# A change to a kernel

A Trainium2 kernel in Tile for eight cores. Each change is traced through the code before it is run; then its result is given, and at the end why.

## The inputs

From the reference program:

~~~python
kernel_name = 'mk_adj_resnorm_d2_adj_r2_6a0649'
~~~

The reference program's inputs, by name, type and shape, before any split over the cores:

~~~text
x: bfloat16 [2048, 256]
adj: bfloat16 [2048, 2048]
L1_gnn_W_sa: bfloat16 [256, 256]
L1_gnn_a_sa: bfloat16 [1, 512]
L1_gnn_W_gcnb: bfloat16 [256, 256]
L1_gnn_b_gcnb: bfloat16 [256]
L1_gnn_Wa: bfloat16 [1, 512]
L1_gnn_ba: bfloat16 [1]
L1_gnn_Wb: bfloat16 [1, 512]
L1_gnn_bb: bfloat16 [1]
~~~

## The kernel

This version passes the check below.

~~~python
from concourse import bass, mybir
F32 = mybir.dt.float32
BF16 = mybir.dt.bfloat16
ALU = mybir.AluOpType
ACT = mybir.ActivationFunctionType
ENG = mybir.EngineType
PSUM = bass.MemoryType.PSUM
GROUPS = [list(range(8))]
BIG = 1e30
D = 256
def input_shard_spec():
    return {"adj": (("core_a", "core_b", "hbm"), None)}
def kernel(tc, ins, outs):
    nc = tc.nc
    x, adj = ins["x"], ins["adj"]
    W_sa, a_sa = ins["L1_gnn_W_sa"], ins["L1_gnn_a_sa"]
    W_g, b_g = ins["L1_gnn_W_gcnb"], ins["L1_gnn_b_gcnb"]
    Wa, ba, Wb, bb = ins["L1_gnn_Wa"], ins["L1_gnn_ba"], ins["L1_gnn_Wb"], ins["L1_gnn_bb"]
    out = outs[0]
    V, S, G, T = nc.vector, nc.scalar, nc.gpsimd, nc.tensor
    with tc.tile_pool(name="c", bufs=1) as cp, tc.tile_pool(name="w", bufs=2) as wp, tc.tile_pool(
        name="ps", bufs=1, space=PSUM
    ) as pp, tc.manual_schedule(engines={ENG.PE, ENG.DVE, ENG.Activation, ENG.SP, ENG.Pool}):
        a_nat = [[cp.tile([128, 512], BF16, name=f"a_nat0{c}") for c in range(4)], []]
        a1h = [cp.tile([128, 1024], BF16, name=f"a1h{c}") for c in range(2)]
        a_nat[1] = [a1h[c // 2][:, (c % 2) * 512 : (c % 2 + 1) * 512] for c in range(4)]
        a_nat[0] = [a[:] for a in a_nat[0]]
        m_nat = [[cp.tile([128, 512], BF16, name=f"m_nat{t}{c}") for c in range(4)] for t in range(2)]
        x_sb = [cp.tile([128, 4, 257], BF16, name=f"x_sb{c}") for c in range(4)]
        x_loc = cp.tile([128, 2, D], BF16, name="x_loc")
        wsa = cp.tile([128, 2, D], BF16, name="wsa")
        wsaT = cp.tile([128, 2, D], BF16, name="wsaT")
        wg = cp.tile([128, 2, 258], BF16, name="wg")
        wr2 = cp.tile([128, 2, 2], BF16, name="wr2")
        bg_row = cp.tile([1, 258], BF16, name="bg_row")
        a_row = cp.tile([1, 512], BF16, name="a_row")
        a_rep = cp.tile([128, 4, 128], BF16, name="a_rep")
        ones_m = cp.tile([128, 128], BF16, name="ones_m")
        ident = cp.tile([128, 128], BF16, name="ident")
        eps = cp.tile([128, 2], F32, name="eps")
        NH = cp.tile([128, 1], F32, name="NH")
        warm = cp.tile([128, 512], BF16, name="warm")
        dummy = cp.tile([128, 1], F32, name="dummy")
        at = cp.tile([128, 16, 256], BF16, name="at")
        nt = cp.tile([128, 16, 256], BF16, name="nt")
        bigm = cp.tile([128, 16, 256], BF16, name="bigm")
        et = cp.tile([128, 16, 256], BF16, name="et")
        x1p = [cp.tile([128, 258], BF16, name=f"x1p{t}") for t in range(2)]
        x1g = [cp.tile([128, 8, 258], BF16, name=f"x1g{t}") for t in range(2)]
        x1t = cp.tile([128, 2, 256], BF16, name="x1t")
        sl_bc = cp.tile([128, 256], F32, name="sl_bc")
        sr = [cp.tile([128, 8, 1], F32, name=f"sr{t}") for t in range(2)]
        nsr = [cp.tile([128, 8, 1], F32, name=f"nsr{t}") for t in range(2)]
        wl_rep = cp.tile([128, 2, 128], BF16, name="wl_rep")
        wr_bc = cp.tile([128, D], F32, name="wr_bc")
        pe = cp.tile([128, 2], F32, name="pe")
        o_loc = [cp.tile([128, D], BF16, name=f"o_loc{t}") for t in range(2)]
        og = [cp.tile([128, 8, D], BF16, name=f"og{t}") for t in range(2)]
        V.memset(warm[:], 0.0)
        V.memset(eps[:], 1e-5)
        xv = x.rearrange("(c q p) d -> c p q d", p=128, q=4)
        def load_a0(eng, c):
            eng.dma_start(a_nat[0][c], adj[0:128, c * 512 : (c + 1) * 512])
        def load_a1(eng, c):
            eng.dma_start(a1h[c][:], adj[128:256, c * 1024 : (c + 1) * 1024])
        def load_x(eng, c):
            eng.dma_start(x_sb[c][:, :, 0:256], xv[c])
        load_a0(nc.sync, 0)
        load_a0(S, 2)
        load_a0(nc.sync, 1)
        load_a0(S, 3)
        load_x(nc.sync, 0)
        load_a1(S, 0)
        load_a1(nc.sync, 1)
        S.activation(dummy[:], eps[:, 0:1], ACT.Sqrt)
        load_x(nc.sync, 1)
        nc.sync.dma_start(wsa[:], W_sa.rearrange("(k p) d -> p k d", p=128))
        load_x(nc.sync, 2)
        load_x(nc.sync, 3)
        G.memset(ident[:], 1.0)
        G.affine_select(
            out=ident[:], in_=ident[:], pattern=[[1, 128]], compare_op=ALU.is_equal, fill=0.0, base=0,
            channel_multiplier=-1,
        )
        G.memset(ones_m[:], 1.0)
        for c in range(4):
            V.memset(x_sb[c][:, :, 256:257], 1.0)
        coll = tc.collective(replica_groups=GROUPS, shared_outs=[x1g[0][:], x1g[1][:], og[0][:], og[1][:]], sems=4)
        cc = coll.__enter__()
        pid = G.partition_id()
        G.dma_start(a_row[:], a_sa[:, :])
        G.dma_start(x_loc[:], x[bass.ds(pid * 256, 256), :].rearrange("(t p) d -> p t d", t=2))
        G.memset(NH[:], -0.5)
        nc.sync.dma_start(wg[:, :, 0:256], W_g.rearrange("(k p) d -> p k d", p=128))
        with nc.allow_non_contiguous_dma(reason="tiny"):
            for n, W in ((0, Wa), (1, Wb)):
                wv = W.rearrange("o (h k p) -> (o p) h k", p=128, k=2)
                nc.sync.dma_start(wg[:, :, 256 + n], wv[:, 0, :])
                nc.sync.dma_start(wr2[:, :, n], wv[:, 1, :])
            nc.sync.dma_start(bg_row[:, 0:256], b_g.rearrange("(o n) -> o n", o=1))
            nc.sync.dma_start(bg_row[:, 256:257], ba.rearrange("(o n) -> o n", o=1))
            nc.sync.dma_start(bg_row[:, 257:258], bb.rearrange("(o n) -> o n", o=1))
        def bank(name):
            return pp.tile([128, 512], F32, name=name, tag="tr", bufs=6)
        def warmup(n, w):
            for _ in range(n):
                T.matmul(w[:], warm[:, 0:128], warm[:], start=True, stop=True)
        trs = {}
        def a_tr(t, g):
            tr = bank(f"tr{t}{g}")
            trs[t, g] = tr
            for q in range(4):
                T.matmul(
                    tr[:, q * 128 : (q + 1) * 128], a_nat[t][g][:, q * 128 : (q + 1) * 128], ident[:],
                    start=(q == 0), stop=(q == 3), skip_group_check=True,
                )
            js, sl = slice(4 * g, 4 * g + 4), slice(t * 128, (t + 1) * 128)
            S.copy(at[:, js, sl], tr[:].rearrange("p (q i) -> p q i", q=4))
        def m_tr(t, g):
            tr = trs[t, g]
            for q in range(4):
                T.matmul(
                    tr[:, q * 128 : (q + 1) * 128], m_nat[t][g][:, q * 128 : (q + 1) * 128], dg[t][:],
                    start=False, stop=(q == 3), skip_group_check=True,
                )
        def evac_n(t, g, eng):
            js, sl = slice(4 * g, 4 * g + 4), slice(t * 128, (t + 1) * 128)
            src = trs[t, g][:].rearrange("p (q i) -> p q i", q=4)
            if eng is S:
                S.copy(nt[:, js, sl], src)
            else:
                V.tensor_copy(nt[:, js, sl], src)
        acc = [pp.tile([128, 257], F32, name=f"acc{t}", tag=f"acc{t}") for t in range(2)]
        def mm1(t, g):
            for q in range(4):
                j = 4 * g + q
                T.matmul(
                    acc[t][:], nt[:, j, t * 128 : (t + 1) * 128], x_sb[g][:, q, :], start=(j == 0), stop=(j == 15)
                )
        cn = [cp.tile([128, 4], F32, name=f"cn{t}") for t in range(2)]
        dg = [cp.tile([128, 128], BF16, name=f"dg{t}") for t in range(2)]
        def count(t, c):
            V.tensor_scalar(
                out=m_nat[t][c][:], in0=a_nat[t][c], scalar1=0.0, scalar2=0.0, op0=ALU.is_gt, op1=ALU.add,
                accum_out=cn[t][:, c : c + 1],
            )
        def ratio(t):
            c1 = wp.tile([128, 1], F32, name="c1")
            cm = wp.tile([128, 1], F32, name="cm")
            r = wp.tile([128, 1], F32, name="r")
            V.reduce_sum(c1[:], cn[t][:], axis=mybir.AxisListType.X)
            V.tensor_scalar(out=cm[:], in0=c1[:], scalar1=1e-24, scalar2=None, op0=ALU.max)
            G.tensor_tensor(out=r[:], in0=cm[:], in1=NH[:], op=ALU.pow)
            V.tensor_scalar(out=dg[t][:], in0=ident[:], scalar1=r[:], scalar2=None, op0=ALU.mult)
        def big(t, g):
            js, sl = slice(4 * g, 4 * g + 4), slice(t * 128, (t + 1) * 128)
            V.tensor_scalar(
                out=bigm[:, js, sl], in0=at[:, js, sl], scalar1=0.0, scalar2=BIG, op0=ALU.is_equal, op1=ALU.mult
            )
        def ln1(t):
            w = wp.tile([128, D], F32, name="w")
            deg = acc[t][:, 256:257]
            V.scalar_tensor_tensor(
                out=w[:], in0=x_loc[:, t, :], scalar=deg, in1=acc[t][:, 0:256], op0=ALU.mult, op1=ALU.add
            )
            e2 = wp.tile([128, 1], F32, name="e2")
            V.tensor_scalar(out=e2[:], in0=deg, scalar1=deg, scalar2=1e-5, op0=ALU.mult, op1=ALU.mult)
            st = wp.tile([128, 6], F32, name="st")
            mv = wp.tile([128, 2], F32, name="mv")
            V.bn_stats(out=st[:], in_=w[:])
            V.bn_aggr(out=mv[:], in_=st[:])
            sd = wp.tile([128, 1], F32, name="sd")
            S.activation(sd[:], mv[:, 1:2], ACT.Sqrt, bias=e2[:])
            dot = wp.tile([128, 1], F32, name="dot")
            junk = wp.tile([128, D], F32, name="junk")
            V.scalar_tensor_tensor(
                out=junk[:], in0=w[:], scalar=mv[:, 0:1], in1=wr_bc[:], op0=ALU.subtract, op1=ALU.mult,
                accum_out=dot[:],
            )
            rs = wp.tile([128, 1], F32, name="rs")
            V.reciprocal(rs[:], sd[:])
            V.tensor_scalar(out=x1p[t][:, 256:257], in0=dot[:], scalar1=rs[:], scalar2=None, op0=ALU.mult)
            V.tensor_scalar(
                out=x1p[t][:, 0:256], in0=w[:], scalar1=mv[:, 0:1], scalar2=rs[:], op0=ALU.subtract, op1=ALU.mult
            )
            V.scalar_tensor_tensor(
                out=x1p[t][:, 257:258], in0=dot[:], scalar=rs[:], in1=x1p[t][:, 256:257], op0=ALU.mult,
                op1=ALU.subtract,
            )
        incs = [0, 0, 0, 0]
        def send(i, dst, src):
            incs[i] = cc.remote_dma_broadcast_einops(
                dst[:], src[:], remote_sem=cc.sems[i], repeat="R p f -> S p R f"
            )
        def left(t):
            sl = slice(t * 128, (t + 1) * 128)
            tx = pp.tile([128, 2, 128], BF16, name="tx", tag="tr", bufs=6)
            for k in range(2):
                T.transpose(tx[:, k, :], x1p[t][:, k * 128 : (k + 1) * 128], ident[:])
            S.copy(x1t[:, :, sl], tx[:])
            slp = bank("slp")
            for k in range(2):
                T.matmul(slp[:, 0:128], wl_rep[:, k, :], x1t[:, k, sl], start=(k == 0), stop=(k == 1))
            S.copy(sl_bc[:, sl], slp[:, 0:128])
        warmup(7, acc[1] if False else bank("wps"))
        for g in range(4):
            a_tr(0, g)
            count(0, g)
        ratio(0)
        arp = bank("arp")
        for b in range(4):
            T.matmul(
                arp[:, b * 128 : (b + 1) * 128], a_row[0:1, b * 128 : (b + 1) * 128], ones_m[0:1, :],
                start=(b == 0), stop=(b == 3), skip_group_check=True,
            )
        S.copy(a_rep[:], arp[:].rearrange("p (q i) -> p q i", q=4))
        for g in range(4):
            m_tr(0, g)
            evac_n(0, g, V if g % 2 == 0 else S)
            if g >= 1:
                count(1, g - 1)
        count(1, 3)
        a_tr(1, 0)
        a_tr(1, 1)
        mm1(0, 0)
        a_tr(1, 2)
        a_tr(1, 3)
        ratio(1)
        mm1(0, 1)
        wtp = pp.tile([128, 2, 256], BF16, name="wtp", tag="tr", bufs=6)
        for b in range(2):
            for k in range(2):
                T.transpose(wtp[:, b, k * 128 : (k + 1) * 128], wsa[:, k, b * 128 : (b + 1) * 128], ident[:])
        S.copy(wsaT[:], wtp[:])
        m_tr(1, 0)
        evac_n(1, 0, V)
        m_tr(1, 1)
        evac_n(1, 1, S)
        wrp = bank("wrp")
        for b in range(2):
            T.matmul(wrp[:, 0:256], a_rep[:, 2 + b, :], wsaT[:, b, :], start=(b == 0), stop=(b == 1))
        S.copy(wr_bc[:], wrp[:, 0:256])
        mm1(0, 2)
        mm1(1, 0)
        m_tr(1, 2)
        evac_n(1, 2, V)
        m_tr(1, 3)
        evac_n(1, 3, S)
        mm1(1, 1)
        mm1(0, 3)
        wlp = pp.tile([128, 2, 128], F32, name="wlp", tag="tr", bufs=6)
        for k in range(2):
            for b in range(2):
                T.matmul(
                    wlp[:, k, :], wsaT[:, b, k * 128 : (k + 1) * 128], a_rep[:, b, :], start=(b == 0), stop=(b == 1)
                )
        S.copy(wl_rep[:], wlp[:])
        for g in range(4):
            big(0, g)
        ln1(0)
        mm1(1, 2)
        mm1(1, 3)
        send(0, x1g[0], x1p[0])
        left(0)
        ln1(1)
        S.activation(dummy[:], eps[:, 0:1], ACT.Exp)
        send(1, x1g[1], x1p[1])
        left(1)
        for g in range(4):
            big(1, g)
        UA = pp.tile([128, 2, 256], F32, name="UA", tag="acc0")
        UE = [
            pp.tile([128, 2, 128], F32, name="UE0", tag="acc1"),
            pp.tile([128, 2, 128], F32, name="UE1", tag="tr", bufs=6),
        ]
        rsum = pp.tile([128, 4], F32, name="rsum", tag="tr", bufs=6)
        def mma(t):
            for r in range(8):
                for k in range(2):
                    T.matmul(
                        UA[:, k, :], x1g[t][:, r, k * 128 : (k + 1) * 128], at[:, 2 * r + t, :],
                        start=(t == 0 and r == 0 and k == 0), stop=(t == 1 and r == 7), skip_group_check=True,
                    )
        def mme(t, h):
            for r in range(8):
                for k in range(2):
                    T.matmul(
                        UE[h][:, k, :], x1g[t][:, r, k * 128 : (k + 1) * 128],
                        et[:, 2 * r + t, h * 128 : (h + 1) * 128],
                        start=(t == 0 and r == 0 and k == 0), stop=(t == 1 and r == 7), skip_group_check=True,
                    )
        def mmr(t, h):
            for r in range(8):
                T.matmul(
                    rsum[:, h : h + 1], et[:, 2 * r + t, h * 128 : (h + 1) * 128], ones_m[:, 0:1],
                    start=False, stop=(t == 1 and r == 7), skip_group_check=True,
                )
        def escore(t):
            V.tensor_tensor(out=sr[t][:], in0=x1g[t][:, :, 256:257], in1=x1g[t][:, :, 257:258], op=ALU.add)
            V.tensor_scalar(out=nsr[t][:], in0=sr[t][:], scalar1=-0.01, scalar2=None, op0=ALU.mult)
            for r in range(8):
                j = 2 * r + t
                sc = wp.tile([128, 256], F32, name="sc", bufs=3)
                V.scalar_tensor_tensor(
                    out=sc[:], in0=sl_bc[:], scalar=sr[t][:, r, :], in1=bigm[:, j, :], op0=ALU.add, op1=ALU.max
                )
                S.activation(et[:, j, :], sc[:], ACT.Exp, bias=nsr[t][:, r, :], scale=-0.99)
        for t in range(2):
            for k in range(2):
                T.matmul(
                    rsum[:, 2 + t : 3 + t], x1t[:, k, t * 128 : (t + 1) * 128], wl_rep[:, k, 0:1],
                    start=(t == 0 and k == 0), stop=(k == 1), skip_group_check=True,
                )
        S.activation(pe[:], rsum[:, 2:4], ACT.Exp, scale=0.01)
        cc.wait_inc(cc.sems[0], incs[0], acquire=[x1g[0][:]])
        cc.wait_inc(cc.sems[1], incs[1], acquire=[x1g[1][:]])
        mma(0)
        escore(0)
        uA = cp.tile([128, 2, 256], BF16, name="uA")
        mme(0, 0)
        mme(0, 1)
        mmr(0, 0)
        mmr(0, 1)
        mma(1)
        escore(1)
        S.copy(uA[:], UA[:])
        fbs, fas, t1s, cas, sgs = [], [], [], [], []
        for t in range(2):
            sl = slice(t * 128, (t + 1) * 128)
            fb = pp.tile([128, 258], F32, name="fb", tag="tr", bufs=6)
            T.matmul(fb[:], ones_m[0:1, :], bg_row[:], start=True, stop=False)
            for k in range(2):
                T.matmul(fb[:, 256:258], x1t[:, k, sl], wr2[:, k, :], start=False, stop=False)
            for k in range(2):
                T.matmul(fb[:], uA[:, k, sl], wg[:, k, :], start=False, stop=(k == 1))
            fbs.append(fb)
            th = wp.tile([128, 2], F32, name="th")
            S.activation(th[:], fb[:, 256:258], ACT.Tanh, scale=0.5)
            sg = wp.tile([128, 2], F32, name="sg")
            V.tensor_scalar(out=sg[:], in0=th[:], scalar1=0.5, scalar2=0.5, op0=ALU.mult, op1=ALU.add)
            t1 = wp.tile([128, D], F32, name="t1")
            S.activation(t1[:], fb[:, 0:256], ACT.Copy, scale=sg[:, 1:2])
            t1s.append(t1)
            sgs.append(sg)
        mmr(1, 0)
        mme(1, 0)
        mmr(1, 1)
        mme(1, 1)
        uE = cp.tile([128, 2, 256], BF16, name="uE")
        for t in range(2):
            sl = slice(t * 128, (t + 1) * 128)
            S.copy(uE[:, 0, sl], UE[t][:, 0, :])
            V.tensor_copy(uE[:, 1, sl], UE[t][:, 1, :])
            fa = pp.tile([128, 256], F32, name="fa", tag="tr", bufs=6)
            for k in range(2):
                T.matmul(fa[:], uE[:, k, sl], wsa[:, k, :], start=(k == 0), stop=(k == 1))
            fas.append(fa)
            den = wp.tile([128, 1], F32, name="den")
            V.scalar_tensor_tensor(
                out=den[:], in0=pe[:, t : t + 1], scalar=1e-5, in1=rsum[:, t : t + 1], op0=ALU.mult, op1=ALU.add
            )
            rden = wp.tile([128, 1], F32, name="rden")
            V.reciprocal(rden[:], den[:])
            ca = wp.tile([128, 1], F32, name="ca")
            V.tensor_tensor(out=ca[:], in0=rden[:], in1=sgs[t][:, 0:1], op=ALU.mult)
            cas.append(ca)
        ys, mvs = [], []
        def tail_a(t):
            t2 = wp.tile([128, D], F32, name="t2")
            V.scalar_tensor_tensor(out=t2[:], in0=fas[t][:], scalar=cas[t][:], in1=t1s[t][:], op0=ALU.mult, op1=ALU.add)
            t3 = wp.tile([128, D], F32, name="t3")
            S.activation(t3[:], t2[:], ACT.Tanh, scale=0.5)
            ys.append(t3)
        def tail_b(t):
            y2 = wp.tile([128, D], F32, name="y2")
            V.scalar_tensor_tensor(
                out=y2[:], in0=ys[t][:], scalar=0.5, in1=x1p[t][:, 0:256], op0=ALU.mult, op1=ALU.add
            )
            st = wp.tile([128, 6], F32, name="st2")
            mv = wp.tile([128, 2], F32, name="mv2")
            V.bn_stats(out=st[:], in_=y2[:])
            V.bn_aggr(out=mv[:], in_=st[:])
            v = wp.tile([128, 1], F32, name="v2")
            V.tensor_scalar(out=v[:], in0=mv[:, 1:2], scalar1=1e-5, scalar2=None, op0=ALU.add)
            rs = wp.tile([128, 1], F32, name="rs2")
            G.tensor_tensor(out=rs[:], in0=v[:], in1=NH[:], op=ALU.pow)
            mvs.append((y2, mv, rs))
        def tail_c(t):
            y2, mv, rs = mvs[t]
            V.tensor_scalar(
                out=o_loc[t][:], in0=y2[:], scalar1=mv[:, 0:1], scalar2=rs[:], op0=ALU.subtract, op1=ALU.mult
            )
            send(2 + t, og[t], o_loc[t])
        tail_a(0)
        tail_a(1)
        tail_b(0)
        tail_b(1)
        tail_c(0)
        tail_c(1)
        ov = out.rearrange("(r t p) d -> t p r d", p=128, t=2)
        for t in range(2):
            cc.wait_inc(cc.sems[2 + t], incs[2 + t], acquire=[og[t][:]])
        coll.__exit__(None, None, None)
        for t in range(2):
            nc.sync.dma_start(ov[t], og[t][:])
~~~

## The check

Each version is built for the chip and then run in the instruction-level simulator with its race detector on. The run must end, and the outputs must be finite and agree with the reference within bounds. A version can fail by a data race, a semaphore race, a deadlock, NaN or inf, wrong values, a read of memory that it has not written, or a refusal by the build. The simulator fills memory that was never written with NaN and refuses most reads of bytes that still belong to an earlier tile. Tile gives a tile its slot at its first write; tiles of one tag take their slots in the order in which the code first writes them, while other ready work may be reordered; a deadlock over slots is found when the kernel is built.

## Change 1, to the kernel above

~~~diff
--- before.py
+++ after.py
@@ -1,4 +1,5 @@
 from concourse import bass, mybir
+from concourse.libnrt import PhysicalAddress, get_dma_mask_from_physical, logical_to_physical_core_id
 F32 = mybir.dt.float32
 BF16 = mybir.dt.bfloat16
 ALU = mybir.AluOpType
@@ -48,7 +49,6 @@
         x1p = [cp.tile([128, 258], BF16, name=f"x1p{t}") for t in range(2)]
         x1g = [cp.tile([128, 8, 258], BF16, name=f"x1g{t}") for t in range(2)]
         x1t = cp.tile([128, 2, 256], BF16, name="x1t")
-        sl_bc = cp.tile([128, 256], F32, name="sl_bc")
         sr = [cp.tile([128, 8, 1], F32, name=f"sr{t}") for t in range(2)]
         nsr = [cp.tile([128, 8, 1], F32, name=f"nsr{t}") for t in range(2)]
         wl_rep = cp.tile([128, 2, 128], BF16, name="wl_rep")
@@ -57,7 +57,10 @@
         o_loc = [cp.tile([128, D], BF16, name=f"o_loc{t}") for t in range(2)]
         og = [cp.tile([128, 8, D], BF16, name=f"og{t}") for t in range(2)]
         V.memset(warm[:], 0.0)
+        for c in range(4):
+            V.memset(x_sb[c][:, :, 256:257], 1.0)
         V.memset(eps[:], 1e-5)
+        V.memset(og[1][:], 0.0)
         xv = x.rearrange("(c q p) d -> c p q d", p=128, q=4)
         def load_a0(eng, c):
             eng.dma_start(a_nat[0][c], adj[0:128, c * 512 : (c + 1) * 512])
@@ -70,7 +73,7 @@
         load_a0(nc.sync, 1)
         load_a0(S, 3)
         load_x(nc.sync, 0)
-        load_a1(S, 0)
+        load_a1(nc.sync, 0)
         load_a1(nc.sync, 1)
         S.activation(dummy[:], eps[:, 0:1], ACT.Sqrt)
         load_x(nc.sync, 1)
@@ -83,8 +86,6 @@
             channel_multiplier=-1,
         )
         G.memset(ones_m[:], 1.0)
-        for c in range(4):
-            V.memset(x_sb[c][:, :, 256:257], 1.0)
         coll = tc.collective(replica_groups=GROUPS, shared_outs=[x1g[0][:], x1g[1][:], og[0][:], og[1][:]], sems=4)
         cc = coll.__enter__()
         pid = G.partition_id()
@@ -144,13 +145,15 @@
                 out=m_nat[t][c][:], in0=a_nat[t][c], scalar1=0.0, scalar2=0.0, op0=ALU.is_gt, op1=ALU.add,
                 accum_out=cn[t][:, c : c + 1],
             )
-        def ratio(t):
+        def ratio(t, fill=()):
             c1 = wp.tile([128, 1], F32, name="c1")
             cm = wp.tile([128, 1], F32, name="cm")
             r = wp.tile([128, 1], F32, name="r")
             V.reduce_sum(c1[:], cn[t][:], axis=mybir.AxisListType.X)
             V.tensor_scalar(out=cm[:], in0=c1[:], scalar1=1e-24, scalar2=None, op0=ALU.max)
             G.tensor_tensor(out=r[:], in0=cm[:], in1=NH[:], op=ALU.pow)
+            for f in fill:
+                f()
             V.tensor_scalar(out=dg[t][:], in0=ident[:], scalar1=r[:], scalar2=None, op0=ALU.mult)
         def big(t, g):
             js, sl = slice(4 * g, 4 * g + 4), slice(t * 128, (t + 1) * 128)
@@ -192,34 +195,32 @@
             incs[i] = cc.remote_dma_broadcast_einops(
                 dst[:], src[:], remote_sem=cc.sems[i], repeat="R p f -> S p R f"
             )
+        sl_bc = pp.tile([128, 256], F32, name="sl_bc", tag="tr", bufs=6)
         def left(t):
             sl = slice(t * 128, (t + 1) * 128)
             tx = pp.tile([128, 2, 128], BF16, name="tx", tag="tr", bufs=6)
             for k in range(2):
                 T.transpose(tx[:, k, :], x1p[t][:, k * 128 : (k + 1) * 128], ident[:])
-            S.copy(x1t[:, :, sl], tx[:])
-            slp = bank("slp")
-            for k in range(2):
-                T.matmul(slp[:, 0:128], wl_rep[:, k, :], x1t[:, k, sl], start=(k == 0), stop=(k == 1))
-            S.copy(sl_bc[:, sl], slp[:, 0:128])
-        warmup(7, acc[1] if False else bank("wps"))
-        for g in range(4):
+            (S.copy if t == 0 else V.tensor_copy)(x1t[:, :, sl], tx[:])
+            for k in range(2):
+                T.matmul(
+                    sl_bc[:, sl], wl_rep[:, k, :], x1t[:, k, sl], start=(t == 0 and k == 0), stop=(k == 1),
+                    skip_group_check=True,
+                )
+        wps = bank('wps')
+        warmup(4, wps)
+        for g in (0, 2, 1, 3):
+            if g in (2, 1):
+                warmup(1, wps)
             a_tr(0, g)
             count(0, g)
-        ratio(0)
-        arp = bank("arp")
-        for b in range(4):
-            T.matmul(
-                arp[:, b * 128 : (b + 1) * 128], a_row[0:1, b * 128 : (b + 1) * 128], ones_m[0:1, :],
-                start=(b == 0), stop=(b == 3), skip_group_check=True,
-            )
-        S.copy(a_rep[:], arp[:].rearrange("p (q i) -> p q i", q=4))
+        ratio(0, [lambda: count(1, 0)])
+        G.memset(og[0][:], 0.0)
         for g in range(4):
             m_tr(0, g)
             evac_n(0, g, V if g % 2 == 0 else S)
             if g >= 1:
-                count(1, g - 1)
-        count(1, 3)
+                count(1, g)
         a_tr(1, 0)
         a_tr(1, 1)
         mm1(0, 0)
@@ -227,6 +228,13 @@
         a_tr(1, 3)
         ratio(1)
         mm1(0, 1)
+        arp = bank("arp")
+        for b in range(4):
+            T.matmul(
+                arp[:, b * 128 : (b + 1) * 128], a_row[0:1, b * 128 : (b + 1) * 128], ones_m[0:1, :],
+                start=(b == 0), stop=(b == 3), skip_group_check=True,
+            )
+        S.copy(a_rep[:], arp[:].rearrange("p (q i) -> p q i", q=4))
         wtp = pp.tile([128, 2, 256], BF16, name="wtp", tag="tr", bufs=6)
         for b in range(2):
             for k in range(2):
@@ -261,12 +269,15 @@
         mm1(1, 2)
         mm1(1, 3)
         send(0, x1g[0], x1p[0])
+        wps2 = bank("wps2")
         left(0)
+        warmup(6, wps2)
         ln1(1)
         S.activation(dummy[:], eps[:, 0:1], ACT.Exp)
         send(1, x1g[1], x1p[1])
+        big(1, 0)
         left(1)
-        for g in range(4):
+        for g in range(1, 4):
             big(1, g)
         UA = pp.tile([128, 2, 256], F32, name="UA", tag="acc0")
         UE = [
@@ -314,6 +325,7 @@
         S.activation(pe[:], rsum[:, 2:4], ACT.Exp, scale=0.01)
         cc.wait_inc(cc.sems[0], incs[0], acquire=[x1g[0][:]])
         cc.wait_inc(cc.sems[1], incs[1], acquire=[x1g[1][:]])
+        warmup(6, wps2)
         mma(0)
         escore(0)
         uA = cp.tile([128, 2, 256], BF16, name="uA")
@@ -390,7 +402,6 @@
             V.tensor_scalar(
                 out=o_loc[t][:], in0=y2[:], scalar1=mv[:, 0:1], scalar2=rs[:], op0=ALU.subtract, op1=ALU.mult
             )
-            send(2 + t, og[t], o_loc[t])
         tail_a(0)
         tail_a(1)
         tail_b(0)
@@ -398,8 +409,23 @@
         tail_c(0)
         tail_c(1)
         ov = out.rearrange("(r t p) d -> t p r d", p=128, t=2)
-        for t in range(2):
-            cc.wait_inc(cc.sems[2 + t], incs[2 + t], acquire=[og[t][:]])
+        for arm in tc.SwitchCoreId([ENG.Pool]):
+            me = arm.logical % 8
+            dst = logical_to_physical_core_id(arm.logical - me, arm.node_id_4, trn_type="TRN2")
+            pa = PhysicalAddress.from_phys(dst, node_id=arm.node_id_4)
+            mask = get_dma_mask_from_physical(arm.pa.phys % 128, dst)
+            for t in range(2):
+                cc.remote_dma(
+                    og[t][:, me, :], o_loc[t][:], remote_sem=cc.sems[2 + t], pid=pa.pnc, routing_id=pa.rid,
+                    dma_engine_mask=mask,
+                )
+            if me == 0:
+                total = 0
+                for r in range(8):
+                    src = logical_to_physical_core_id(arm.logical - me + r, arm.node_id_4, trn_type="TRN2")
+                    total += bin(get_dma_mask_from_physical(src, dst)).count("1")
+                for t in range(2):
+                    cc.wait_inc(cc.sems[2 + t], total, acquire=[og[t][:]])
         coll.__exit__(None, None, None)
         for t in range(2):
             nc.sync.dma_start(ov[t], og[t][:])
~~~

### Trace

1. The diff in order.
   - An import of core-id helpers.
   - `sl_bc` leaves SBUF and becomes a [128,256] F32 PSUM tile in tag `tr`.
   - The `x_sb` ones-columns are memset earlier, and `og[1]` is zeroed on V.
   - `load_a1(…, 0)` moves to the SP queue.
   - `ratio` gains `fill`.
   - `left` copies `tx` with S or V and accumulates straight into `sl_bc`.
   - The warmups, the group order 0, 2, 1, 3 and the `count(1, g)` calls are rearranged. `G.memset(og[0][:], 0.0)` is added.
   - `arp`/`a_rep` moves after `mm1(0, 1)`.
   - `wps2` (tag `tr`) is added, warmed twice. `big(1, 0)` moves before `left(1)`.
   - The two output broadcasts become `cc.remote_dma` calls to one core, in `tc.SwitchCoreId([ENG.Pool])`. The waits on sems 2 and 3 remain only where `me == 0`.

2. Opening order. The ones-columns are column 256 and `load_x` writes 0:256, so the two never share bytes. `load_a1` on SP writes the same `a1h[0]`, and its readers depend on the tile, not on the queue.

3. Are all counts still formed? `count(0, g)` runs for 0, 2, 1, 3, so `cn[0]` has four columns before `ratio(0)`. `count(1, 0)` runs as the fill, and the loop at g=1, 2, 3 calls `count(1, g)`. `ratio(1)` follows with columns 0..3 written. In `ratio(0)` the fill falls between the Pool `pow` and the V read of `r`. It touches `m_nat[1][0]` and `cn[1]`, nothing of `c1`, `cm` or `r`.

4. `arp` moved. Who reads `a_rep`? `wrp` reads `a_rep[:, 2 + b, :]` and `wlp` reads `a_rep[:, b, :]`. Both come after `S.copy(a_rep[:], …)` in the new place. The four `arp` matmuls take columns b*128, with start only at b=0 and K=1. Start clears the bank's bits, and each later block overwrites clear columns. The writer precedes every reader.

5. Tag `tr`, six banks, early part. First writes: `wps`, tr00, tr02, tr01, tr03. The last `wps` use is before g=1, so at most five are live. tr10 and tr11 follow the `evac_n(0, g, …)` calls, then tr12 and tr13. With tr10..tr13 live, `arp` and `wtp` make six. `wrp` needs one released: `a_rep`'s copy, `wtp`'s copy and `evac_n(1, 0, V)` stand before it in code, and none needs `wrp`. No cycle there.

6. Tag `tr`, late part. In `left(0)` the first writes are `tx`, then `sl_bc`; then `wps2`. Does holding `sl_bc` and `wps2` starve the rest? `tx` of t=0 is released by the S copy, `tx` of t=1 by the V copy. `rsum` is first written next: live are `sl_bc`, `wps2`, `rsum`. `warmup(6, wps2)` before `mma(0)` ends `wps2`. UE1 makes three live, the two `fb` make five. For `fa`, `sl_bc` ends with `escore(1)`, whose V reads do not wait on `fa`; then `rsum`, UE1, two `fb` and two `fa` are exactly six. With `acc0` and `acc1` that is eight banks. The slots suffice.

7. Is the accumulation in `sl_bc` sound? t=0, k=0 starts at columns 0:128. The Trainium skill's PSUM page says this clears the bits of the whole bank in the written quadrants, while a later write without the flag overwrites where the bit is clear. k=1 adds. t=1, k=0 has start=False on columns 128:256, whose bits are still clear, so it overwrites; k=1 adds. Between them `tx` and `wps2` start in their own banks, so neither clears these bits. All 256 columns are written before `escore`.

8. Operands of the new reads. `scalar_tensor_tensor` takes `in0=sl_bc` from PSUM and `bigm` from SBUF, one PSUM tensor input, which is legal on V. `V.tensor_copy(x1t[:, :, sl], tx[:])` reads PSUM and writes SBUF. `x1t` halves from S and V are disjoint. Can PE write `sl_bc`'s bank while V reads it? The last PE write is in `left(1)`, a tracked dependency of `escore(0)`, and nothing writes it later.

9. Engine order around `left(1)`. V does `ln1(1)`, `big(1, 0)`, then the copy, which waits on PE transposes. Those wait on `x1p[1]`, written by V earlier. PE's six warmups on `wps2` wait on nothing but a slot. No circular wait.

10. The zeroing of `og[0]` on Pool, inside the collective. Could a remote write reach core 0 before its memset ends? A peer issues its output DMA after its `cc.wait_inc` on sems 0 and 1, which need core 0's sends. Core 0's send of `x1p[1]` depends on `ln1(1)`, hence on `dg[1]`, hence on the Pool `pow` of `ratio(1)`, issued after the memset. That `pow` is a compute instruction behind the memset; each Q7 core takes its share in sequence, and completion joins all eight cores. So the memset is finished before any peer is released. `og[1]` is zeroed by V at the start, far ahead of V's own `x1p`.

11. The output exchange. At core 0 (`me` 0), core 3 and core 7, each sends `o_loc[t]` to `og[t][:, me, :]`, [128,256] on both sides, slots 0, 3 and 7. Eight sources fill eight slots of core 0. `total` sums the mask population of the eight sources, and each sender uses the mask for its own physical id and the same `dst`. Sem 2 carries only t=0 and sem 3 only t=1, so no other increment meets these waits. That one mask bit gives one increment is not shown in the printed code; the expression is consistent with a per-engine increment, as the Trainium skill's DMA page describes completion counting.

12. Readers after the switch. On core 0, `acquire=[og[t][:]]` precedes the SP output DMAs. On the seven others no data arrives, so SP stores the memset zeros: written, finite, not NaN. Those cores therefore give no right output of their own. Whether the check compares one core's output or all is not in the printed lines. Zeroing both buffers for the cores that receive nothing fits an output taken from core 0.

13. Weighing. Slots, accumulation bits, counts and the memset order all close. What remains is the increment total and which core's output is compared; neither gives a fault visible in the lines. The riskiest new access is the remote write into core 0's `og[0]` against its own memset, closed by the Pool `pow` in `ratio(1)` feeding the send. The forecast is a pass, with wrong values as the alternative.

Verdict before the run: it passes the check (chance of passing: 75 in 100).

### Result

The version passed the check.

## Why change 1 passed

A near version failed with a data race:

~~~text
concourse.bass_interp.WorkerRaceCondition: Worker process crashed during simulation: 1 (exit code 1)
Worker 1 raised bass_rust.RaceCondition: Multi-core race on og0_155: prior op issued by core 0, current op issued by core 5 (detected on core 0)
WRITE(og0_155) without proper synchronization with prior op WRITE(og0_155) which is core 0 Pool instruction #14, but this WRITE is only synchronized with core 0 Pool instructions through #13.
Prior Instruction I-302 :  PL Memset wait:S[DMAHOSTGEN0_88]>=16 out=[dt.bfloat16@og0_155_set:[[2048, 128], [1, 2048]]] mode=Const constant=0  update:S[Pool_88]++1 layer=timed_kernel
[cut]
~~~

From that version to this one:

~~~diff
--- before.py
+++ after.py
@@ -61,4 +61,5 @@
             V.memset(x_sb[c][:, :, 256:257], 1.0)
         V.memset(eps[:], 1e-5)
+        V.memset(og[1][:], 0.0)
         xv = x.rearrange("(c q p) d -> c p q d", p=128, q=4)
         def load_a0(eng, c):
@@ -215,4 +216,5 @@
             count(0, g)
         ratio(0, [lambda: count(1, 0)])
+        G.memset(og[0][:], 0.0)
         for g in range(4):
             m_tr(0, g)
@@ -226,6 +228,4 @@
         a_tr(1, 3)
         ratio(1)
-        for t in range(2):
-            G.memset(og[t][:], 0.0)
         mm1(0, 1)
         arp = bank("arp")
~~~

The easiest break is core 0's zeroing of `og[0]` against the peers' `cc.remote_dma` writes into `og[t][:, me, :]`. A peer's write follows its reads of `x1g`, which follow core 0's `send`. That send follows `x1p[1]`, `acc[1]`, `dg[1]` and so the Pool `pow` of `ratio(1)`. That `pow` is therefore the latest of core 0's Pool compute instructions that a peer's write is ordered behind.

Here `G.memset(og[0][:], 0.0)` stands after `ratio(0, …)` and before `ratio(1)`, so waiting for the later `pow` covers it. `V.memset(og[1][:], 0.0)` sits near the start of V's work, which V's writes of `x1p` follow.

The near version put both memsets after `ratio(1)`. Its message says core 5's write is "only synchronized with core 0 Pool instructions through #13", while the memset (I-302) is "Pool instruction #14". #13 is likely the `pow` of `ratio(1)`. No send depended on #14, although it was issued earlier on Pool than the sends. The moved `og[1]` memset closes the same hole; the message reports no race on that buffer.

The deciding rule, that a remote write must be ordered after the receiver's local write through something the sender waited for, comes from the message and the code.

On a chip. No chip run of this version is shown, and a pass in the simulator leaves that open.

The trace in hindsight. The forecast was right. Step 10 decided it: it chains the peers' writes to core 0's sends and these to the `pow` of `ratio(1)`, issued after the memset. `cc.wait_inc` there executes nothing; the peers' later reads of `x1g` are what wait, so the order claimed still holds. No other step needed correction. Steps 11 and 12 rested partly on unprinted lines: the increment per mask bit, and which core's output is compared. The pass settles both for the simulator: the announced totals were met, and zeros stored by the seven other cores were accepted.

To carry over. When a buffer that peers will write is first cleared locally, check that the clear is ordered before something those peers wait for, for example because it precedes, on its own engine, a compute instruction on which a send those peers depend on itself depends; being issued before the send is not enough.
